# A change to a kernel

A Trainium2 kernel in raw Bass. Each change is traced through the code before it is run; then its result is given, and at the end why.

## The inputs

From the reference program:

~~~python
kernel_name = 'mk_prb_d1_jaxref_r4_9d34b8'
_drawn_inputs = setup_inputs
def setup_inputs(seed: int=0):
    np.random.seed(seed)
    _w = jnp.asarray
    def _L0_attn_setup():
        import jax, jax.numpy as jnp
        import numpy as np
        B, L, C, H, W = (4, 1024, 256, 16, 128)
        D = C // H
        STRIDE = W // 2
        def _local_attention(x, w_qkv, b_qkv, w_out, b_out):
            b, l, c = x.shape
            pad = -l % W
            x = jnp.pad(x, ((0, 0), (0, pad), (0, 0)))
            lp = l + pad
            qkv = (x @ w_qkv + b_qkv).reshape(b, lp, 3, H, D).transpose(2, 0, 3, 1, 4)
            q, k, v = (qkv[0], qkv[1], qkv[2])
            nw = (lp - W) // STRIDE + 1
            idx = jnp.arange(nw)[:, None] * STRIDE + jnp.arange(W)[None, :]
            qw = q[:, :, idx, :]
            kw = k[:, :, idx, :]
            vw = v[:, :, idx, :]
            scores = jnp.einsum('bhnqd,bhnkd->bhnqk', qw, kw) / jnp.sqrt(jnp.float32(D))
            probs = jax.nn.softmax(scores, axis=-1)
            ow = jnp.einsum('bhnqk,bhnkd->bhnqd', probs, vw)
            o = ow.transpose(0, 2, 3, 1, 4).reshape(b, nw * W, c)
            o = o @ w_out + b_out
            return o[:, :l, :]
        key = jax.random.key(seed)
        k0, k1, k2 = jax.random.split(key, 3)
        s = 0.02
        return {'x': jax.random.normal(k0, (B, L, C), jnp.float32), 'w_qkv': jax.random.normal(k1, (C, 3 * C), jnp.float32) * s, 'b_qkv': jnp.zeros((3 * C,), jnp.float32), 'w_out': jax.random.normal(k2, (C, C), jnp.float32) * s, 'b_out': jnp.zeros((C,), jnp.float32)}
    _L0_attn_in = _L0_attn_setup()
    def _L0_ffn_setup():
        import jax, jax.numpy as jnp
        import numpy as np
        TOP_K = 2
        key = jax.random.key(seed)
        k1, k2, k3, k4 = jax.random.split(key, 4)
        B, T, D, H, E = (2, 512, 256, 512, 8)
        x = jax.random.normal(k1, (B, T, D), dtype=jnp.float32)
        w12 = jax.random.normal(k2, (E, 2 * H, D), dtype=jnp.float32) * D ** (-0.5)
        w3 = jax.random.normal(k3, (E, D, H), dtype=jnp.float32) * H ** (-0.5)
        gate_w = jax.random.normal(k4, (E, D), dtype=jnp.float32) * D ** (-0.5)
        return {'x': x, 'w12': w12, 'w3': w3, 'gate_w': gate_w}
    _L0_ffn_in = _L0_ffn_setup()
    _d = {'L0_attn_x': _L0_attn_in['x'], 'L0_attn_w_qkv': _L0_attn_in['w_qkv'], 'L0_attn_b_qkv': _L0_attn_in['b_qkv'], 'L0_attn_w_out': _L0_attn_in['w_out'], 'L0_attn_b_out': _L0_attn_in['b_out'], 'L0_ffn_w12': _L0_ffn_in['w12'], 'L0_ffn_w3': _L0_ffn_in['w3'], 'L0_ffn_gate_w': _L0_ffn_in['gate_w']}
    _x0 = _d['L0_attn_x']
    _d['L0_attn_x'] = jax.random.normal(jax.random.fold_in(jax.random.key(seed), 1), (8, 512, 256), dtype=_x0.dtype)
    del _x0
    return _d
def setup_inputs(seed=0):
    import zlib
    import numpy as np
    out = dict(_drawn_inputs(seed))
    spreads = {'L0_attn_b_qkv': (0.0, 0.285), 'L0_attn_b_out': (0.0, 0.1)}
    factors = {'L0_attn_w_qkv': 7.014}
    for name, (base, spread) in spreads.items():
        noise = np.random.default_rng([zlib.crc32(name.encode()), seed]).standard_normal(out[name].shape)
        drawn = base * np.exp(spread * noise) if base else spread * noise
        out[name] = jnp.asarray(drawn.astype(out[name].dtype))
    for name, factor in factors.items():
        out[name] = (out[name] * factor).astype(out[name].dtype)
    return out
~~~

## The kernel

This version passes the check below. Parts that the changes do not touch are left out, as marked.

~~~python
from contextlib import ExitStack
import concourse.bass as bass
from concourse import mybir
F32 = mybir.dt.float32
BF16 = mybir.dt.bfloat16
F32R = mybir.dt.float32r
I32 = mybir.dt.int32
U32 = mybir.dt.uint32
ALU = mybir.AluOpType
ACT = mybir.ActivationFunctionType
AX_X = mybir.AxisListType.X
AX_XY = mybir.AxisListType.XY
P = 128
B, L, D = 8, 512, 256
NC_D = D // P
TB = L // P
NT = B * TB
H, HD = 16, 16
WIN, STRIDE = 128, 64
NWIN = L // WIN
SPAN = STRIDE * (NWIN - 1) + WIN
HH = H // 2
UNITS = 2 * NWIN
HQ = HH // 2
SCALE = float(HD) ** -0.5
E, FH = 8, 512
# ... lines 27 to 31 left out
EARLY = 4
FIRST_EXPERTS = 1
LATE = 6
PLACES_POOL = (0, 0, 8, 16)
PLACES_ACT = 24
PLACES_EACH = 4
PLACES_FROM = PLACES_POOL[-1] + PLACES_ACT
LAST = B - 1
MAP_UNIT = 2
EXACT_UP = 4
DOWN_ORDER = (3, 4, 0, 1, 2, 5, 6, 7)
DOWN_AT = (0, 1, 4, 6, 8)
BY_DVE_ALONE = 2
EXTRA = 2
OWN = 3
LATER = {4: 2, 5: 0, 6: 1}
FIRST_LATER = min(LATER)
WU, WD = NC_D * 2 * FH, FC * D
WE = WU + WD
EPS = 1e-5
BANK = 512
FAR = -3.0e38
ROUND = 1.5 * 2.0 ** 23
GROUPS = ((0, 3), (3, 2), (5, 1))
NLEV = 6
STK = NLEV * HD
DEEP = STK + 2 * HH
BLOCKS = (0, 2, 1, 3)
CHUNKS = 4
NPART = 3
# ... lines 62 to 67 stand in the diff
        self.n = start
    def add(self, k=1):
        self.n += k
        return self.n
    def now(self, less=0):
        return self.n - less
def wait_some(eng, sem, value):
    if not (isinstance(value, int) and value == 0):
        eng.wait_ge(sem, value)
def layer(nc, x, wqkv, bqk, bv, wout, bout, gate, wexp, out):
    with ExitStack() as ctx:
        def sb(name, shape, dt=F32):
            return ctx.enter_context(nc.sbuf_tensor(name, shape, dt))
        def shared(name, shape, dt):
            with nc.sbuf_tensor(name, shape, dt) as buffer:
                return buffer
        def sem(name):
            return ctx.enter_context(nc.semaphore(name))
        xn_dram = nc.dram_tensor("xn_scratch", (B * L, D), F32, kind="Internal").ap()
        ys_dram = nc.dram_tensor("ys_scratch", (DUMP_ROW + SLOT_TILES * P, D), F32, kind="Internal").ap()
        pd_dram = nc.dram_tensor("parts_scratch", (B, 2, 2, NLEV, P, SPAN), BF16, kind="Internal").ap()
        xt_dram = nc.dram_tensor("xt_scratch", (B, P, NC_D, SPAN), F32, kind="Internal").ap()
# ... lines 90 to 97 left out
        stack = H * SPAN // 2
        DOWN_HIGH = shared_behind(stack, "DOWN_HIGH", [P, E, FC * D], F32R)
        QALL = sb("QS", [P, 2, H, SPAN], BF16)
        QS = QALL[0:STK]
        BETWEEN = sb("BETWEEN", [P, E * FC * D - 2 * stack])
        KS = sb("KS", [DEEP, 2, H, SPAN], BF16)[:, ::-1]
        HOT = sb("HOT", [DEEP, HH], BF16)[STK:DEEP]
        EJ = sb("EJ", [1, XS_TILES], I32)[:]
        XTS = shared("XTS", [P, 2, 2, NC_D, P], F32R)
        HTS = shared_behind(4 * D, "HTS", [P, 2, FC, P], F32R)
        WORK = sb("WORK", [P, 4928])
        VW = sb("VW", [P, NWIN, HH, 3 * HD])
        WQKV = sb("WQKV", [P, NC_D, 3 * D])
# ... lines 111 to 117 left out
        SMALL = sb("SMALL", [P, 4 + HH])
        BQK, MNEG = SMALL[:, 0:4], SMALL[:, 4:4 + HH]
        MH = sb("MH", [P, 2, 2 * HH], BF16)
# ... lines 121 to 123 left out
        nq = 4 * SPAN // 2
        PARTS = WORK[:, 0:NPART * nq].bitcast(BF16).rearrange("p (l k t) -> p l k t", l=NPART, k=4)
        at = NPART * nq
        REST = WORK[:, at:at + SPAN]
        at += SPAN
        XNT = WORK[:, at:at + NC_D * SPAN].rearrange("p (c t) -> p c t", c=NC_D)
        at += NC_D * SPAN
        PT = WORK[:, at:at + 4 * BANK].rearrange("p (r n) -> p r n", r=4)
        assert at + 4 * BANK <= 4928
        at = 0
        def work(n):
            nonlocal at
            at += n
            assert at <= 4928
            return WORK[:, at - n:at]
# ... lines 139 to 141 left out
        assert at <= NPART * nq + SPAN
        at = NPART * nq + 3 * SPAN + 2 * BANK
        HID = work(2 * FH).rearrange("p (b n) -> p b n", b=2)
        YS = (SIDE[:], OTS[:].rearrange("p c n -> p (c n)"))
        at = 0
        def temp(n, dt=F32):
            nonlocal at
            at += n
            assert at <= E * WE
            v = WALL[:, at - n:at]
            return v if dt == F32 else v.bitcast(dt)
        at = EARLY * WE
# ... lines 154 to 167 left out
        assert at <= LATE * WE
        at = LATE * WE
# ... lines 170 to 196 left out
        spare = QALL[:, 1].rearrange("p h t -> p (h t)")[:, 0:2 * n].bitcast(F32)
# ... lines 198 to 201 left out
        MAP = temp(2 * XS_TILES).rearrange("p (v j) -> p v j", v=2)
# ... lines 203 to 205 left out
        def values_of(n):
            return VW[:, n].rearrange("p h (k d) -> p k h d", k=3)[:, 0:3:2]
        def values_in(bk):
            return bk.rearrange("p (k h d) -> p k h d", k=2, d=HD)
# ... lines 210 to 212 left out
        PS = ctx.enter_context(nc.psum_tensor("PS", [P, 8 * BANK], F32))
        def bank(k, n=1):
# ... lines 215 to 218 left out
        O_BANK, T_BANK, W_BANK, R_BANK = bank(4), bank(5), bank(6), bank(7)
        SHIFT_ROW = T_BANK[STK:DEEP, 0:P // 2].bitcast(BF16)
        TOK_BANK = (bank(5), bank(6))
        FIRST_BANK = (bank(2), bank(3), bank(0), bank(1))
        FIRST_VALUES = (bank(4), bank(7))
# ... lines 224 to 233 left out
        std_ready = sem("std_ready")
        xn_ready = sem("xn_ready")
        tok_full, tok_free = sem("tok_full"), sem("tok_free")
        first_full = sem("first_full")
        values_taken = sem("values_taken")
        temps_done = sem("temps_done")
        xt_out = [None] + [sem(f"xt_out{b}") for b in range(1, B)]
        gates_full, gates_taken = sem("gates_full"), sem("gates_taken")
        xnt_in = sem("xnt_in")
        bv_ready = sem("bv_ready")
        hot_made = sem("hot_made")
        mask_ready = sem("mask_ready")
        ranks_full, ranks_taken = sem("ranks_full"), sem("ranks_taken")
        gap_ready = sem("gap_ready")
        e2_ready = sem("e2_ready")
        bases_ready = sem("bases_ready")
        xn_out = sem("xn_out")
        early_done = sem("early_done")
        tiles_ready = sem("tiles_ready")
        places_made, tags_made = sem("places_made"), sem("tags_made")
# ... lines 254 to 260 stand in the diff
        o_full, o_free = sem("o_full"), sem("o_free")
        sides_ready, recip_ready, turned_ready = sem("sides_ready"), sem("recip_ready"), sem("turned_ready")
        own_scaled, later_scaled = sem("own_scaled"), sem("later_scaled")
        own_ready, later_ready = sem("own_ready"), sem("later_ready")
        r_full, r_free = sem("r_full"), sem("r_free")
        part0_ready = sem("part0_ready")
        parts_ready = sem("parts_ready")
        parts_out = [sem(f"parts_out{blk}") for blk in range(4)]
        stack_in = [[sem(f"stack_in{par}_{half}") for half in range(2)] for par in range(2)]
        scored = sem("scored")
        weights_in = sem("weights_in")
        phase_done = sem("phase_done")
        y_stored = sem("y_stored")
        xs_in = [sem("xs_in0"), sem("xs_in1")]
        xt_full, xt_high, xt_free = sem("xt_full"), sem("xt_high"), sem("xt_free")
        rows_out = sem("rows_out")
        high_ready = [sem("high_ready0"), sem("high_ready1")]
        low_ready = [sem("low_ready0"), sem("low_ready1")]
        h1_full, silu_ready = sem("h1_full"), sem("silu_ready")
        h2_full, hid_done = sem("h2_full"), sem("hid_done")
        ht_full, ht_high, ht_free = sem("ht_full"), sem("ht_high"), sem("ht_free")
# ... lines 282 to 291 left out
        def counts():
            return {k: Count() for k in ("T", "W", "S", "ST", "O", "R", "PV", "NB", "QK")}
# ... lines 294 to 296 left out
        def weights_of(eng, j, half):
            at = eng.value_load(EJ[0:1, bass.ds(j, 1)], min_val=0, max_val=E - 1) * WE
            return WALL[:, bass.ds(at, 2 * NC_D * FH)].rearrange("p (c h n) -> p c h n", c=NC_D, h=2)[:, :, half, :]
# ... lines 300 to 305 left out
        def _(sp):
            xv = x.rearrange("(t p) d -> p t d", p=P)
            for g in range(4):
                sp.dma_start(XN[:, 8 * g:8 * g + 8, :], xv[:, 8 * g:8 * g + 8, :]).then_inc(x_in[g], 16)
            nv = xn_dram.rearrange("(t p) d -> p t d", p=P)
            def store_xn(g):
                sp.wait_ge(xn_ready, 8 * g + 8)
                sp.dma_start(nv[:, 8 * g:8 * g + 8, :], XN[:, 8 * g:8 * g + 8, :]).then_inc(xn_out, 16)
            def store_xt(src):
                sp.wait_ge(tok_free, 2 * src + 2)
                sp.dma_start(xt_dram[src], XT[src][:, :, 0:SPAN]).then_inc(xt_out[src], 16)
            def outs(nb, half):
                for n in (2 * half, 2 * half + 1):
                    blk = BLOCKS[n]
                    sp.wait_ge(parts_ready, nb * 4 + n + 1)
                    to = pd_dram[nb, blk // 2, blk % 2].rearrange("l p t -> p l t")
                    if blk < 2:
                        for l, (row, rows) in enumerate(GROUPS):
                            sp.dma_start(to[:, row:row + rows, :],
                                         PARTS[:, l:l + 1, blk, :].to_broadcast([P, rows, SPAN])
                                         ).then_inc(parts_out[blk], 16)
                    else:
                        sp.dma_start(to[:, 0:NPART, :], PARTS[:, :, blk, :]).then_inc(parts_out[blk], 16)
            def backs(nb, par, half):
                for blk in BLOCKS[2 * half:2 * half + 2]:
                    of = pd_dram[nb, blk // 2, half].rearrange("l (d h) t -> (l d) (h t)", h=HH)
                    sp.wait_ge(parts_out[blk], PARTS_OUT[blk // 2] * (nb + 1))
                    stack = (QS, KS)[blk // 2][0:STK, par, half * HH:(half + 1) * HH]
                    if blk < 2:
                        sp.dma_start(stack, of).then_inc(stack_in[par][half], 16)
                    else:
                        for row, rows in GROUPS:
                            sp.dma_start(stack[HD * row:HD * (row + rows)], of[0:HD * rows]
                                         ).then_inc(stack_in[par][half], 16)
            store_xn(0)
            store_xn(1)
            outs(0, 0)
            outs(0, 1)
            backs(0, 0, 0)
            backs(0, 0, 1)
            store_xt(1)
            store_xt(2)
# ... lines 348 to 354 stand in the diff
            store_xn(2)
            for src in range(4, B - 1):
                store_xt(src)
            store_xn(3)
            store_xt(B - 1)
            for src in range(2, B):
                sp.wait_ge(xt_out[src], 16)
            rv = rows_dram.rearrange("(t p) d -> p t d", p=P)
            ov = out.rearrange("(t p) d -> p t d", p=P)
            def load_experts(first, last):
                for e in range(first, last):
                    n = WE // CHUNKS
                    for c in range(CHUNKS):
                        w = slice(e * WE + c * n, e * WE + (c + 1) * n)
                        sp.dma_start(WALL[:, w], wexp[:, w]).then_inc(weights_in if e < LATE else late_in, 16)
            yv = ys_dram[0:DUMP_ROW].rearrange("(k t p) d -> p t k d", k=2, p=P)
            def rest(b):
                t = slice(b * TB, (b + 1) * TB)
                sp.dma_start(XR[:, t, :], xv[:, t, :]).then_inc(rest_in[b], 16)
                for k in range(2):
                    sp.dma_start(YG[:, t, k, :], yv[:, t, k, :]).then_inc(rest_in[b], 16)
            def rows_back(b):
                t = slice(b * TB, (b + 1) * TB)
                sp.dma_start(XN[:, t, :], rv[:, t, :]).then_inc(rows_in[b], 16)
                rest(b)
            def begin(b):
                if b:
                    sp.wait_ge(probs_ready, 2 * UNITS * b + 2)
# ... lines 383 to 385 left out
            def send(b):
                sp.wait_ge(r_free, b * NWIN + (NWIN + 1))
                t = slice(b * TB, (b + 1) * TB)
                sp.dma_start(ov[:, t, :], XN[:, t, :]).then_inc(out_done, 16)
            def keep(b):
                sp.wait_ge(r_free, (b + 1) * NWIN + 1)
                t = slice(b * TB, (b + 1) * TB)
                sp.dma_start(rv[:, t, :], XN[:, t, :]).then_inc(rows_out, 16)
            begin(0)
            load_experts(FIRST_EXPERTS, EARLY - 1)
            sp.wait_ge(early_done, 1)
# ... lines 397 to 399 left out
            sp.wait_ge(map_done, 1)
# ... lines 401 to 404 left out
            sp.wait_ge(rows_out, 16 * EXTRA)
            sp.wait_ge(y_stored, 1)
            sp.dma_start(KS[STK:DEEP, 1], KS[STK:DEEP, 0]).then_inc(hot_back, 16)
            def send_later(n, b):
                sp.wait_ge(later_ready, (n + 1) * TB)
                t = slice(b * TB, (b + 1) * TB)
                sp.dma_start(ov[:, t, :], XR[:, t, :]).then_inc(out_done, 16)
# ... lines 412 to 427 left out
            for n in range(NWIN):
                sp.wait_ge(r_free, LAST * NWIN + n + 2)
                t = LAST * TB + n
                sp.dma_start(ov[:, t, :], XN[:, t, :]).then_inc(out_done, 16)
            sp.wait_ge(out_done, 16 * (B - 1 + NWIN))
        @block.gpsimd
        def _(pool):
# ... lines 435 to 448 left out
            for part in range(2):
                one(pool.affine_select(out=HOT, in_=HOT, compare_op=ALU.not_equal, fill=1.0, base=-HH * part,
                                       pattern=[[-1, HH]], channel_multiplier=1))
# ... lines 452 to 480 left out
            def make_places(part):
                for i in range(PLACES_POOL[part], PLACES_POOL[part + 1]):
# ... lines 483 to 490 left out
            def combine(t, first, ready):
# ... lines 492 to 494 left out
                pool.tensor_tensor(out=total, in0=total, in1=YG[:, t, 1, :], op=ALU.add).then_inc(ready, 1)
# ... lines 496 to 499 left out
            def later(b, n):
# ... lines 501 to 505 left out
                else:
                    pool.wait_ge(r_free, src * NWIN + n + 2)
                combine(src * TB + n, XN[:, src * TB + n, :], later_ready)
            def find_slots():
# ... lines 510 to 512 left out
                for k, one_hot in enumerate((OH1, OH2)):
# ... lines 514 to 560 left out
            for b in range(EXTRA, B):
                for n in range(NWIN):
# ... lines 563 to 566 left out
                    if b * NWIN + n < B * NWIN - 1:
                        divide(b * NWIN + n)
            pool.wait_ge(sides_ready, 2 * B * NWIN)
            pool.wait_ge(r_full, B * NWIN - 1)
            for k in range(NC_D):
                pool.wait_ge(recip_ready, B * NWIN + k)
# ... lines 573 to 575 left out
        def _(act):
            c = counts()
            act.dma_start(WQKV[:], wqkv).then_inc(consts_in, 16)
# ... lines 579 to 587 left out
            def take_sqrt(g):
                act.wait_ge(var_ready, g + 1)
                act.activation(STD[:, 8 * g:8 * g + 8], VAR[:, 8 * g:8 * g + 8], ACT.Sqrt).then_inc(std_ready, 1)
            def take_part(blk, bk, full, n):
                wait_some(act, parts_out[blk], PARTS_OUT[blk // 2] * ((c["NB"].add() - 1) // 4))
                act.wait_ge(full, n)
                act.activation(PARTS[:, 0, blk, :], bk[:, 0:SPAN], ACT.Identity,
                               bias=BQK[:, blk:blk + 1]).then_inc(part0_ready, 1)
            def load_expert(e):
                n = WE // CHUNKS
                for c in range(CHUNKS):
                    w = slice(e * WE + c * n, e * WE + (c + 1) * n)
                    act.dma_start(WALL[:, w], wexp[:, w]).then_inc(weights_in, 16)
            def hot_rows(par, half):
                act.activation(KS[STK:DEEP, par, half * HH:(half + 1) * HH, :],
                               HOT.unsqueeze(2).to_broadcast([2 * HH, HH, SPAN]), ACT.Copy).then_inc(hot_made, 1)
            act.wait_ge(consts_made, HOT_MADE)
            hot_rows(0, 0)
            take_sqrt(0)
            hot_rows(0, 1)
# ... lines 608 to 616 stand in the diff
            for i in range(NT // 2):
                if i % 3 == 0 and i // 3 < FIRST_EXPERTS:
                    act.wait_ge(x_in[3], 16)
                    load_expert(i // 3)
                b = 2 * i // TB
                act.wait_ge(tok_full, i + 1)
                act.activation(XT[b][:, :, i % 2 * 2 * P:(i % 2 + 1) * 2 * P],
                               TOK_BANK[i % 2].rearrange("p (c n) -> p c n", c=NC_D), ACT.Copy).then_inc(tok_free, 1)
                if i == 1:
# ... lines 626 to 633 stand in the diff
                if i % 2 == 0 and i >= 4:
                    take_gates(i // 2 - 2)
            take_gates(B - 2)
            take_gates(B - 1)
            def take_shift(par, u):
                n, half = u // 2, u % 2
                to = QALL[STK:DEEP, par, half * HH:(half + 1) * HH, n * STRIDE:n * STRIDE + WIN]
                act.wait_ge(t_full, c["T"].add())
                act.activation(to, SHIFT_ROW.unsqueeze(1).to_broadcast([2 * HH, HH, WIN]), ACT.Copy
                               ).then_inc(t_free, 1)
            def exps(u, q):
                act.wait_ge(st_full, c["ST"].add())
                act.activation(PT[:, 2 * (u % 2) + q, :], ST_BANK[q], ACT.Exp, scale=SCALE).then_inc(probs_ready, 1)
            def sides():
                n = c["O"].add()
                act.wait_ge(o_full, n)
                wait_some(act, turned_ready, n - 1)
                act.activation(SIDE[:], O_SUMS, ACT.Copy).then_inc(sides_ready, 1)
                act.activation(DENS, O_COUNTS, ACT.Copy).then_inc(sides_ready, 1)
                act.wait_ge(sides_ready, 2 * n)
                act.sem_inc(o_free, 1)
            def scale(t, src, ready):
                act.wait_ge(rest_in[src], 48)
                for k in range(2):
                    act.activation(YG[:, t, k, :], YG[:, t, k, :], ACT.Copy, scale=PW[:, k, t:t + 1]).then_inc(ready, 1)
            def part_of_places(i):
                lo = PLACES_POOL[-1] + i * PLACES_EACH
                if i == 0:
                    act.wait_ge(tiles_ready, 2)
                for s in range(lo, lo + PLACES_EACH):
                    act.activation(place(s), LANE, ACT.Abs, bias=LESS[:, s:s + 1]).then_inc(apart, 1)
                act.wait_ge(apart, (i + 1) * PLACES_EACH)
                at = lo if lo < PLACES_A else lo - PLACES_A
                of = (PLACE_A if lo < PLACES_A else PLACE_B)[:, at:at + PLACES_EACH, :]
                act.activation(of, of, ACT.Relu, bias=ONE8[:, 0:1], scale=-1.0).then_inc(act_places, 1)
            def batch(b):
                last = b == LAST
                for u in range(UNITS):
                    if not (last and u == UNITS - 1) and not (b == EXTRA and u == 0):
# ... lines 673 to 680 stand in the diff
                        scale(b * TB + u // 2, b, own_scaled)
                    if b == 0 and u == 1:
                        act.wait_ge(gap_ready, 2)
                        act.activation(E2, PA, ACT.Exp).then_inc(e2_ready, 1)
                        act.wait_ge(xn_out, 64)
                    if u % 2 == 1:
                        if b == EXTRA and u == 1:
# ... lines 688 to 694 stand in the diff
                    if UNITS - 4 <= b * UNITS + u < UNITS + 2:
                        part_of_places(b * UNITS + u - UNITS + 4)
            def bring_table(of):
                act.activation(PROBE, BQK[:, 0:1], of)
            bring_table(ACT.Exp)
            take_shift(0, 0)
            act.wait_ge(xt_out[1], 16)
            act.wait_ge(xt_out[2], 16)
            exps(0, 0)
            exps(0, 1)
            for stage in range(2):
                if stage == 0:
                    for b in range(EXTRA):
                        batch(b)
                    take_shift(EXTRA % 2, 1)
                else:
                    for b in range(EXTRA, B):
                        batch(b)
                    break
                def high_part(j, k, half, used=None):
# ... lines 715 to 717 left out
                    act.activation(WS[:, 1 - k, half, 0], weights, ACT.Copy
# ... lines 719 to 723 left out
                act.wait_ge(probs_ready, c["ST"].now() + 2)
# ... lines 725 to 727 left out
                def take_ht(j):
                    act.wait_ge(ht_full, j + 1)
                    act.activation(HTS[:, 0], bank(6).rearrange("p (c n) -> p c n", c=FC), ACT.Copy
                                   ).then_inc(ht_high, 1)
                def take_exact_xt(j, k):
                    act.wait_ge(xt_full, j + 1)
                    act.activation(EXACT_XTS[:, k], bank(4 + k)[:, 0:D].rearrange("p (c n) -> p c n", c=NC_D),
                                   ACT.Copy).then_inc(xt_free, 1)
                def take_xt(j, k):
                    act.wait_ge(xt_full, j + 1)
                    act.activation(XTS[:, k, 0], bank(4 + k)[:, 0:D].rearrange("p (c n) -> p c n", c=NC_D),
                                   ACT.Copy).then_inc(xt_high, 1)
                def take_y(j, k, stored):
                    act.wait_ge(y_full, j + 1)
                    wait_some(act, y_out[k], 16 * stored)
                    act.activation(YS[k], bank(7)[:, 0:D], ACT.Copy).then_inc(ys_ready, 1)
                def high_down(n):
# ... lines 745 to 747 left out
                    act.activation(DOWN_HIGH[:, e], WALL[:, e * WE + WU:(e + 1) * WE], ACT.Copy
# ... lines 749 to 792 left out
        def _(dve):
# ... lines 794 to 806 left out
            for s in (r_free, w_free, ys_ready):
# ... lines 808 to 811 left out
            def variance(g):
                lo, hi = 8 * g, 8 * g + 8
                dve.wait_ge(x_in[g], 16)
                for t in range(lo, hi):
                    dve.bn_stats(out=STAT[:, t, :], in_=XN[:, t, :]).then_inc(dve_step, 1)
                    step.add()
                dve.wait_ge(dve_step, step.now())
                me, mo = STAT[:, lo:hi, 1], STAT[:, lo:hi, 4]
                ve, vo = STAT[:, lo:hi, 2], STAT[:, lo:hi, 5]
                mean, var, dif, tmp = MEAN[:, lo:hi], VAR[:, lo:hi], DIF[:, lo:hi], TMP[:, lo:hi]
# ... lines 822 to 832 left out
            def normalise(g):
                lo, hi = 8 * g, 8 * g + 8
                rs, var, tmp = RS[:, lo:hi], VAR[:, lo:hi], TMP[:, lo:hi]
                dve.wait_ge(std_ready, g + 1)
                link(dve.reciprocal(out=rs, in_=STD[:, lo:hi]))
# ... lines 838 to 841 left out
                for t in range(lo, hi):
# ... lines 843 to 846 left out
            def split(n, first=False):
                blk = BLOCKS[n]
                wait_some(dve, parts_ready, c["QK"].now())
                dve.wait_ge(part0_ready, c["QK"].add())
                dve.wait_ge(*((first_full, n + 1) if first else (w_full, c["W"].add())))
                bk = FIRST_BANK[blk] if first else W_BANK
                rest = dve.scalar_tensor_tensor(out=REST, in0=bk[:, 0:SPAN], scalar=BQK[:, blk:blk + 1],
# ... lines 854 to 856 left out
                else:
                    rest.then_inc(w_free, 1)
                    dve.wait_ge(w_free, c["W"].now() + 1)
# ... lines 860 to 919 left out
            def take_max():
                k = c["S"].now() % 2
                wait_some(dve, mh_ready, c["S"].now())
                dve.wait_ge(s_full, c["S"].add())
                red(MNEG, S_BANKS.rearrange("p (h k) -> p h k", k=WIN), ALU.max, negate=True).then_inc(s_free, 1)
                dve.wait_ge(s_free, c["S"].now())
                link(dve.tensor_copy(MH[:, k, 0:HH], MNEG))
                tt(MH[:, k, HH:2 * HH], MNEG, MH[:, k, 0:HH], ALU.subtract).then_inc(mh_ready, 1)
# ... lines 928 to 962 left out
            def take_map():
# ... lines 964 to 966 left out
                hi, lo = MAP[:, 0, :], MAP[:, 1, :]
                link(dve.scalar_tensor_tensor(out=MA, in0=hi, scalar=float(P), in1=lo, op0=ALU.mult, op1=ALU.add))
                link(ts(MB, hi, 0.0, float(P), ALU.is_gt, ALU.mult))
                link(tt(MA, MA, MB, ALU.subtract))
                link(ts(MB, hi, float(NT), float(B * L), ALU.is_gt, ALU.mult))
                link(tt(MB, MA, MB, ALU.subtract))
                link(dve.scalar_tensor_tensor(out=MAP[:, 1, :], in0=hi, scalar=0.0, in1=DUMP, op0=ALU.is_equal,
# ... lines 974 to 989 left out
            def batch(b, first=None):
                last = b == LAST
                pending = b and not ends(b - 1)
                for u in range(UNITS):
                    if not last and u < 4:
                        split(u)
                    if not (last and u >= UNITS - 3):
# ... lines 997 to 999 left out
                    if first == 0:
# ... lines 1001 to 1009 left out
                            dve.wait_ge(tiles_ready, 2)
                        if u >= 4:
                            tags(u - 4)
                        if u == UNITS - 1:
                            tags(4)
                    if first == 1:
                        if u < 2:
                            tags(5 + u)
                        if u == 0:
                            places()
                        if u == 1:
                            tags(7)
                        if u == MAP_UNIT:
                            take_map()
                            finish_map()
                    if b == 0 and u == 3:
                        dve.wait_ge(xn_out, 64)
                    if u == 1 and pending:
                        project(b - 1, NWIN - 1)
                    if last and u == UNITS - 1:
                        invert_last()
# ... lines 1031 to 1037 stand in the diff
                        for n in range(*DOWN_AT[0:2]):
                            low_down(n)
                    project(b, NWIN - 1)
            for stage in range(2):
                if stage == 0:
                    for b in range(EXTRA):
                        batch(b, first=b)
                else:
                    for b in range(EXTRA, B):
                        batch(b)
                    break
                dve.wait_ge(r_free, c["R"].now() + 1)
                def hidden(j, k):
                    dve.wait_ge(silu_ready, j + 3)
                    dve.wait_ge(h2_full, j + 1)
                    tt(HID[:, k, :], HID[:, k, :], bank(2 * k + 1), ALU.mult).then_inc(hid_done, 1)
                def low_xt(j, k):
                    dve.wait_ge(xt_high, j + 1 - EXACT_UP)
                    tt(XTS[:, k, 1], bank(4 + k)[:, 0:D].rearrange("p (c n) -> p c n", c=NC_D),
                       XTS[:, k, 0].bitcast(F32), ALU.subtract).then_inc(xt_free, 1)
                def low_ht(j):
# ... lines 1059 to 1077 left out
                        low_xt(j + 2, k)
                        low_part(dve, j + 2, k, 1)
                with dve.Fori(EXACT_UP // 2, SLOT_TILES // 2) as i:
                    for k in range(2):
                        j = 2 * i + k
                        low_ht(j)
                        low_part(dve, j + 2, k, 0)
                        hidden(j + 1, 1 - k)
                        low_xt(j + 2, k)
                        low_part(dve, j + 2, k, 1)
                low_ht(SLOT_TILES - 1)
                dve.wait_ge(low_ready[1], XS_TILES - EXACT_UP)
                dve.sem_inc(phase_done, 1)
                dve.wait_ge(phase_done, 3)
        @block.tensor
        def _(pe):
            c = counts()
            def mm(o, a, b, start=True, stop=True):
                return pe.matmul(o, a, b, start=start, stop=stop)
            def project_block(o, blk, xt, full):
                for ch in range(NC_D):
# ... lines 1099 to 1106 stand in the diff
            def turn_pair(i):
                pe.wait_ge(xn_ready, 2 * i + 2)
                if i > 1:
                    pe.wait_ge(tok_free, i - 1)
                for ch in range(NC_D):
                    for k in range(2):
                        last = pe.transpose(TOK_BANK[i % 2][:, (2 * ch + k) * P:(2 * ch + k + 1) * P],
                                            XN[:, 2 * i + k, ch * P:(ch + 1) * P], IDF[:])
                last.then_inc(tok_full, 1)
# ... lines 1116 to 1122 stand in the diff
                                  XT[b][:, ch, j * P:(j + 1) * P], ch == 0, ch == NC_D - 1)
                last.then_inc(gates_full, 1)
            def turn_gates(b):
                pe.wait_ge(gates_taken, b + 1)
                to = G_BANK.rearrange("p (b j e) -> p b j e", b=B, j=TB)[:, b]
                mm(to, GTS[:, b % 2, :], IDF[:].rearrange("p (j e) -> p j e", j=TB)[:, :, 0:E]).then_inc(scored, 1)
            for i in range(NT // 2):
                turn_pair(i)
                if i == 1:
                    pe.wait_ge(gate_in, 16)
                    pe.wait_ge(consts_in, 80)
# ... lines 1134 to 1140 stand in the diff
                if i % 2 == 1 and i >= 3:
                    gates(i // 2 - 1)
            turn_gates(B - 2)
            gates(B - 1)
            pe.wait_ge(bv_ready, NC_D)
            for ch in range(NC_D):
                last = mm(BV_BANK, BVB[:, ch, :], WOUT[:, ch, :], ch == 0, ch == NC_D - 1)
            turn_gates(B - 1)
            def queries_keys(blk):
                pe.wait_ge(w_free, c["W"].now() + 1)
# ... lines 1151 to 1158 stand in the diff
                mm(bank(7)[:, 0:NT * E], BEFORE, MASK.rearrange("p t e -> p (t e)"))
                mm(bank(7)[:, NT * E:2 * NT * E], ONES, MASK.rearrange("p t e -> p (t e)")).then_inc(ranks_full, 1)
            def scores(par, u):
                n, half = u // 2, u % 2
                wait_some(pe, s_free, c["S"].now())
                w = slice(n * STRIDE, n * STRIDE + WIN)
                for h in range(HH):
                    last = mm(S_BANKS[:, h * WIN:(h + 1) * WIN], QS[:, par, half * HH + h, w],
                              KS[0:STK, par, half * HH + h, w])
                last.then_inc(s_full, 1)
                c["S"].add()
            def shift_row():
                g = c["T"].now()
                pe.wait_ge(mh_ready, g + 1)
                wait_some(pe, t_free, g)
                pe.transpose(SHIFT_ROW, MH[:, g % 2, :], IDB).then_inc(t_full, 1)
                c["T"].add()
            def shifted(par, u):
                n, half = u // 2, u % 2
                w = slice(n * STRIDE, n * STRIDE + WIN)
                pe.wait_ge(t_free, c["ST"].now() // 2 + 1)
                for q in range(2):
                    pe.wait_ge(probs_ready, c["ST"].now() + 1)
# ... lines 1182 to 1188 stand in the diff
                n, half = u // 2, u % 2
                if half == 0:
                    pe.wait_ge(o_free, c["O"].now() + 1)
                pe.wait_ge(probs_ready, 2 * c["PV"].now() + 4)
                c["PV"].add()
                cols = slice(half * HD, half * HD + 2 * HD)
                for kind in range(2):
                    for h in range(HH):
                        group, chunk = h % HQ, h // HQ
                        at = kind * D + chunk * P
                        last = mm(O_BANK[group * GROUP:(group + 1) * GROUP, at:at + P],
                                  UNIT[:, cols] if kind else VW[:, n, h, cols],
                                  PT[:, 2 * (u % 2) + chunk, group * WIN:(group + 1) * WIN],
                                  half == 0 and kind == 0 and chunk == 0, half == 1 and kind == 1 and chunk == 1)
                if half:
                    last.then_inc(o_full, 1)
                    c["O"].add()
            def project():
                pe.wait_ge(turned_ready, c["R"].now() + 1)
                pe.wait_ge(r_free, c["R"].now() + 1)
                for ch in range(NC_D):
                    if c["R"].now() == B * NWIN - 1 and ch:
                        pe.wait_ge(turned_ready, B * NWIN + ch)
                    last = mm(R_BANK[:, 0:D], OTS[:, ch, :], WOUT[:, ch, :], ch == 0, ch == NC_D - 1)
# ... lines 1213 to 1219 left out
            scores(0, 1)
            shift_row()
            scores(0, 2)
            shift_row()
            shifted(0, 0)
            def slot_map():
                pe.wait_ge(r_free, c["R"].now() + 1)
                pe.wait_ge(places_made, KT - PLACES_ACT)
                pe.wait_ge(act_places, PLACES_ACT // PLACES_EACH)
                for q in range(8):
                    pe.wait_ge(tags_made, 2 * q + 2)
                    for s in range(q * PIECE, (q + 1) * PIECE):
                        last = mm(MAP_BANK, place(s), TAG[:, s, :, :].rearrange("p v j -> p (v j)"),
                                  s == 0, s == KT - 1)
                last.then_inc(map_full, 1)
            def batch(b, first=None):
                par, last, ends = b % 2, b == LAST, b in (EXTRA - 1, LAST)
                for u in range(UNITS):
                    if not last:
                        if u == 0:
# ... lines 1240 to 1246 stand in the diff
                    elif not last:
                        k = u + 3 - UNITS
                        if k < 2:
                            pe.wait_ge(stack_in[1 - par][k], STACK_IN * ((b + 1) // 2 + 1))
                        scores(1 - par, k)
                    weighted(u)
                    if u < UNITS - 1:
                        shifted(par, u + 1)
                    elif not last:
                        if b == EXTRA:
                            pe.wait_ge(hot_back, 16)
                        shifted(1 - par, 0)
                    if not (last and u >= UNITS - 2):
                        shift_row()
                    if first == 0 and u == 1:
                        ranks()
                    if first == 0 and u == 3:
                        pe.wait_ge(ranks_taken, 1)
                    if first == 1 and u == MAP_UNIT:
                        slot_map()
# ... lines 1267 to 1272 left out
            for stage in range(2):
# ... lines 1274 to 1280 left out
                pe.wait_ge(r_full, c["R"].now())
                pe.wait_ge(o_free, c["O"].now() + 1)
                pe.wait_ge(t_free, c["T"].now())
                pe.wait_ge(w_free, c["W"].now() + 1)
                pe.wait_ge(s_free, c["S"].now())
                pe.wait_ge(probs_ready, c["ST"].now() + 2)
# ... lines 1287 to 1289 left out
                def tokens(j, k):
                    pe.wait_ge(xs_in[k], (j - k) * 8 + 16)
                    pe.wait_ge(xt_free, j + 1)
                    for ch in range(NC_D):
                        last = pe.transpose(bank(4 + k)[:, ch * P:(ch + 1) * P], XS[:, k, ch * P:(ch + 1) * P], IDF[:])
                    last.then_inc(xt_full, 1)
                def up(j, k, half):
                    full, free = ((h1_full, silu_ready), (h2_full, hid_done))[half]
# ... lines 1298 to 1302 left out
                    for ch in range(NC_D):
                        for lx, lw in ((0, 0), (0, 1), (1, 0)):
                            last = mm(bank(2 * k + half), XTS[:, k, lx, ch, :],
                                      WS[:, 1 - k, half, lw, ch, :], n == 0, n == 3 * NC_D - 1)
                            n += 1
                    last.then_inc(full, 1)
# ... lines 1309 to 1314 left out
                def exact_up(j, k, half, e):
                    full, free = ((h1_full, silu_ready), (h2_full, hid_done))[half]
# ... lines 1317 to 1319 left out
                    for ch in range(NC_D):
                        last = mm(bank(2 * k + half), EXACT_XTS[:, k, ch],
                                  WALL[:, bass.ds(e * WE + (2 * ch + half) * FH, FH)], ch == 0, ch == NC_D - 1)
                    last.then_inc(full, 1)
                high_parts = DOWN_HIGH[:].rearrange("p e n -> p (e n)")
                def down(j, e):
# ... lines 1326 to 1328 left out
                    for f in range(FC):
                        high = high_parts[:, bass.ds(e * WD + f * D, D)]
                        for part, of in ((0, high), (1, high), (0, DOWN_LOW[:, bass.ds(e * WE + f * D, D)])):
                            last = mm(bank(7)[:, 0:D], HTS[:, part, f, :], of, n == 0, n == 3 * FC - 1)
# ... lines 1333 to 1341 left out
                pe.wait_ge(r_free, c["R"].now() + 1)
# ... lines 1343 to 1376 left out
def kernel(**inputs):
# ... lines 1378 to 1383 left out
    def by_lane(w):
        return np.swapaxes(w.reshape(*w.shape[:-1], 4, HH, HD), -1, -2).reshape(w.shape)
# ... lines 1386 to 1406 left out
~~~

## The check

Each version is built for the chip and then run in the instruction-level simulator with its race detector on. The run must end, and the outputs must be finite and agree with the reference within bounds. A version can fail by a data race, a semaphore race, a deadlock, NaN or inf, wrong values, a read of memory that it has not written, or a refusal by the build. The simulator fills memory that was never written with NaN and refuses most reads of bytes that still belong to an earlier tile. The race detector takes semaphore waits and drains, with what follows from them, as order. Queue order serves between TensorE's matmuls and transposes, except in the row-tile case below; on another engine it does not order a compute instruction's write after an earlier compute instruction's read, whatever the distance. It also counts as data races, when nothing orders them, two engines on one PSUM bank and 32-partition quadrant, reads included; two matmuls from different row tiles of one tiling mode into one bank and quadrant; and two Pool instructions in which different Q7 cores both read or both write the same 16 partitions, the cores being counted from each operand's start partition. A wait on an engine's compute instruction covers its earlier compute instructions. Most reads of SBUF or PSUM bytes last written under another tensor's name are refused, padding included.

## Change 1, to the kernel above

~~~diff
--- before.py
+++ after.py
@@ -62,6 +62,9 @@
 STACK_IN = (1 + len(GROUPS)) * 16
 PARTS_OUT = (len(GROUPS) * 16, 16)
 GROUP = 32
+VBLOCKS = -(-SPAN // P)
+BLOCK_USES = 4 + VBLOCKS
+VTAKES = (((0, 0, P), (1, STRIDE, P)), ((2, 0, P), (1, 0, STRIDE)), ((3, STRIDE, P),), ((3, 0, STRIDE),))
 PLACES_A = 36
 class Count:
     def __init__(self, start=0):
@@ -254,7 +257,7 @@
         apart, act_places = sem("apart"), sem("act_places")
         map_full, map_taken, map_done = sem("map_full"), sem("map_taken"), sem("map_done")
         t_full, t_free = sem("t_full"), sem("t_free")
-        w_full, w_free = sem("w_full"), sem("w_free")
+        w_full, w_free, block_taken = sem("w_full"), sem("w_free"), sem("block_taken")
         s_full, s_free = sem("s_full"), sem("s_free")
         mh_ready = sem("mh_ready")
         st_full, probs_ready = sem("st_full"), sem("probs_ready")
@@ -348,7 +351,7 @@
             store_xt(3)
             def load_tokens(b, first=False):
                 if not first:
-                    sp.wait_ge(w_full, b * 8)
+                    sp.wait_ge(w_full, b * BLOCK_USES)
                 sp.dma_start(XNT, xt_dram[b + 1]).then_inc(xnt_in, 16)
             sp.wait_ge(xt_out[1], 16)
             load_tokens(0, True)
@@ -608,9 +611,11 @@
             take_sqrt(1)
             hot_rows(1, 0)
             hot_rows(1, 1)
-            def take_values(n, bk, full, ready):
+            def take_values(i, bk, full, ready):
                 act.wait_ge(full[0], full[1])
-                act.activation(values_of(n), values_in(bk), ACT.Copy).then_inc(ready, 1)
+                for n, lo, hi in VTAKES[i]:
+                    last = act.activation(values_of(n)[lo:hi], values_in(bk)[lo:hi], ACT.Copy)
+                last.then_inc(ready, 1)
             def take_gates(b):
                 act.wait_ge(gates_full, b + 1)
                 act.activation(GTS[:, b % 2, :], GT_BANK[:, b % 2, :], ACT.Copy).then_inc(gates_taken, 1)
@@ -626,8 +631,8 @@
                     act.wait_ge(consts_in, 80)
                     for n, blk in enumerate(BLOCKS):
                         take_part(blk, FIRST_BANK[blk], first_full, n + 1)
-                    for n in range(NWIN):
-                        take_values(n, FIRST_VALUES[n // 2][:, n % 2 * D:(n % 2 + 1) * D], (first_full, 6 + n // 2 * 2),
+                    for take, n in enumerate((0, 1, 1, 2)):
+                        take_values(take, FIRST_VALUES[n // 2][:, n % 2 * D:(n % 2 + 1) * D], (first_full, 6 + n // 2),
                                     values_taken)
                 if i in (3, 10):
                     take_sqrt(2 + i // 10)
@@ -673,8 +678,10 @@
                         take_shift((b + (u + 1) // UNITS) % 2, (u + 1) % UNITS)
                     if not last and u < 4:
                         take_part(BLOCKS[u], W_BANK, w_full, c["W"].add())
-                    elif not last and u < UNITS - 1:
-                        take_values(u - 4, W_BANK[:, 0:D], (w_full, c["W"].add()), w_free)
+                    elif not last and u == 4:
+                        take_values(0, W_BANK[:, 0:D], (w_full, c["W"].add()), w_free)
+                    elif not last and u == UNITS - 2:
+                        take_values(1, W_BANK[:, 0:D], (w_full, c["W"].add()), block_taken)
                     if b in LATER and u % 2 == 0:
                         scale(LATER[b] * TB + u // 2, LATER[b], later_scaled)
                     if b >= OWN and u % 2 == 1:
@@ -688,7 +695,8 @@
                             act.wait_ge(y_stored, 1)
                         sides()
                     if u == UNITS - 1 and not last:
-                        take_values(NWIN - 1, W_BANK[:, 0:D], (w_full, c["W"].add()), w_free)
+                        take_values(2, W_BANK[:, 0:D], (w_full, c["W"].now()), w_free)
+                        take_values(3, W_BANK[:, D:2 * D], (w_full, c["W"].add()), w_free)
                     if not (last and u == UNITS - 1):
                         exps((u + 1) % UNITS, 0)
                         exps((u + 1) % UNITS, 1)
@@ -1031,7 +1039,7 @@
                     if u % 2 == 1 and u > 1:
                         project(b, u // 2 - 1)
                 if not last:
-                    c["W"].add(NWIN)
+                    c["W"].add(VBLOCKS)
                 if ends(b):
                     if not last:
                         invert()
@@ -1099,8 +1107,9 @@
                     last = mm(o, WQKV[:, ch, blk * P:(blk + 1) * P], xt[:, ch, 0:SPAN], ch == 0, ch == NC_D - 1)
                 last.then_inc(full, 1)
             def project_values(o, n, xt, full):
+                rows = min(P, SPAN - n * P)
                 for ch in range(NC_D):
-                    last = mm(o, xt[:, ch, n * STRIDE:n * STRIDE + WIN], WQKV[:, ch, 2 * D:3 * D],
+                    last = mm(o[0:rows], xt[:, ch, n * P:n * P + rows], WQKV[:, ch, 2 * D:3 * D],
                               ch == 0, ch == NC_D - 1)
                 last.then_inc(full, 1)
             pe.wait_ge(consts_made, IDENTITY_MADE)
@@ -1116,7 +1125,7 @@
             def gates(b):
                 pe.wait_ge(tok_free, 2 * b + 2)
                 if b == 0:
-                    pe.wait_ge(values_taken, NWIN)
+                    pe.wait_ge(values_taken, len(VTAKES))
                 for ch in range(NC_D):
                     for j in range(TB):
                         last = mm(GT_BANK[j * GROUP:(j + 1) * GROUP, b % 2, :], GW[:, ch, :],
@@ -1134,7 +1143,7 @@
                     pe.wait_ge(tok_free, 2)
                     for blk in BLOCKS:
                         project_block(FIRST_BANK[blk][:, 0:SPAN], blk, XT[0], first_full)
-                    for n in range(NWIN):
+                    for n in range(VBLOCKS):
                         project_values(FIRST_VALUES[n // 2][:, n % 2 * D:(n % 2 + 1) * D], n, XT[0], first_full)
                 if i % 2 == 1 and i >= 5:
                     turn_gates(i // 2 - 2)
@@ -1151,8 +1160,9 @@
                 project_block(W_BANK[:, 0:SPAN], blk, XNT, w_full)
                 c["W"].add()
             def values(n):
-                pe.wait_ge(w_free, c["W"].now() + 1)
-                project_values(W_BANK[:, 0:D], n, XNT, w_full)
+                last = n == VBLOCKS - 1
+                pe.wait_ge(w_free, c["W"].now() + (0 if last else 1))
+                project_values(W_BANK[:, D:2 * D] if last else W_BANK[:, 0:D], n, XNT, w_full)
                 c["W"].add()
             def ranks():
                 pe.wait_ge(mask_ready, 2)
@@ -1182,7 +1192,14 @@
                     for hq in range(HQ):
                         h = q * HQ + hq
                         o = ST_BANK[q][:, hq * WIN:(hq + 1) * WIN]
-                        last = mm(o, KS[:, par, half * HH + h, w], QALL[0:DEEP, par, half * HH + h, w])
+                        moving = QALL[0:DEEP, par, half * HH + h, w]
+                        if n % 2 == 0:
+                            last = mm(o, KS[:, par, half * HH + h, w], moving)
+                        else:
+                            for part in range(2):
+                                at = (n + 1 - part) * STRIDE
+                                last = mm(o[part * STRIDE:(part + 1) * STRIDE],
+                                          KS[:, par, half * HH + h, at:at + STRIDE], moving)
                     last.then_inc(st_full, 1)
                     c["ST"].add()
             def weighted(u):
@@ -1240,7 +1257,7 @@
                             pe.wait_ge(xnt_in, b * 16 + 16)
                         if u < 4:
                             queries_keys(BLOCKS[u])
-                        else:
+                        elif u < BLOCK_USES:
                             values(u - 4)
                     if u < UNITS - 3:
                         scores(par, u + 3)
~~~

### Trace

1. The diff, hunk by hunk.
- Constants: `VBLOCKS`, `BLOCK_USES`, `VTAKES`.
- New semaphore `block_taken`.
- `load_tokens` waits `w_full` at `b * BLOCK_USES`.
- `take_values` copies row ranges of a block into windows of `VW`.
- First value takes: `first_full`, banks 4 and 7.
- ACT batch: take 0 at u=4, take 1 at u=6.
- ACT u=7: takes 2 and 3, from `W_BANK[:, 0:D]` and `W_BANK[:, D:2*D]`.
- DVE: `c["W"].add(VBLOCKS)`.
- `project_values`: blocks of 128 tokens, the last one shorter.
- `gates`: `values_taken` at `len(VTAKES)`.
- PE first projections: `VBLOCKS` trips.
- PE `values`: last block in the high half of the bank, with a smaller wait.
- `shifted`: two 64-column matmuls for odd windows.
- PE batch: `elif u < BLOCK_USES`.

2. Constants. NWIN=4, SPAN=64*3+128=320, so VBLOCKS=3 (128, 128 and 64 rows) and BLOCK_USES=7. Blocks hold tokens 0..127, 128..255 and 256..319. Window 0 is block 0 and window 2 is block 1. Window 1 gets rows 64..127 from block 0 (tokens 64..127) and rows 0..63 from block 1 (tokens 128..191). Window 3 gets rows 64..127 from block 1 (192..255) and rows 0..63 from block 2 (256..319). Odd windows therefore hold their keys with the halves swapped.

3. Do the transposed scores swap the same way? For n=1, part 0 writes `o[0:64]` from keys at 128, part 1 writes `o[64:128]` from keys at 64. For n=3 the starts are 256 and 192, and 256+64=320 stays inside. The rows of `PT` and `VW` match, and the sum over keys does not depend on their order. The maximum in `scores` is over all keys too. Outputs start at partitions 0 and 64, legal column positions, and both parts contract over the same DEEP=112 rows, hence one row tile. Each group is one starting matmul in its own quadrants. `st_full` rides on the later part; the Trainium skill (TensorE page) says MATMULs complete in program order. Values agree.

4. First projections. `first_full` reaches 4 after the query/key blocks, then 5, 6, 7. Block 0 goes to bank 4 columns 0..255, block 1 to bank 4 columns 256..511, block 2 to bank 7 rows 0..63. The takes wait at 6, 6, 6, 7 (`6 + n // 2`, n=0,1,1,2). Value 6 covers both writes to bank 4; take 3 reads only `[0:64]` of bank 7, all written. `values_taken` rises once per take, 4 in all, as `gates(0)` asks. Each increment sits on the last activation and covers the earlier one.

5. `VW` overwrites. Could take 0 overwrite window 1 while PE reads it? ACT waits for `values(0)`, which PE issues at u=4 after `weighted(3)`. Take 1 writes window 2 but waits only for `values(1)`, issued at PE u=5 before `weighted(5)`. However ACT ran `sides()` at u=5, waiting `o_full` = 4b+3, given by `weighted(5)`. That closes it. Takes 2 and 3 follow `sides()` at u=7, which waits for `weighted(7)`. The next reader, `weighted(0)` of batch b+1, waits `probs_ready` at 16(b+1)+4, from exps placed after those takes. All closed.

6. Counts of W in batch 0. PE uses the bank 7 times. `w_full` is 1..4 for queries/keys, 5, 6, 7 for values. ACT waits 5 at u=4, 6 at u=6, then `now()`=6 and `add()`=7 at u=7. DVE adds 4 and 3. `w_free` starts at 1, as the PE waits of `now() + 1` require, rises 4 by DVE, 1 by take 0, 2 by takes 2 and 3: again 7 per batch. The next `queries_keys` waits 8, met only after both final takes. `load_tokens(1)` waits `w_full` 7, the last read of XNT. No deadlock and no drift.

7. Does anything order the last block's write against take 1's read of the same bank? `values(2)` at PE u=6 runs `pe.wait_ge(w_free, c["W"].now() + (0 if last else 1))` with W=6, hence `w_free` ≥ 6. That was already demanded by `values(1)` (W=5, 5+1). It says only that take 0 is done. It then writes `W_BANK[:, D:2*D]` rows 0..63, quadrants 0 and 1 of bank 6.
Take 1 at ACT u=6 reads `W_BANK[:, 0:D]` in all rows after `w_full` ≥ 6, given by `values(1)` at PE u=5. It increments `block_taken`. No line of the diff waits on `block_taken`, and the name is new, so unchanged lines cannot.

8. Might other waits put take 1 before `values(2)`? Just before it PE runs, at the end of u=5, `shifted(par, 6)`: `t_free` ≥ 7, from `take_shift` of unit 6 in ACT u=5, and `probs_ready` ≥ 13 and 14, from the exps of unit 5 in ACT u=4. Then `shift_row` for unit 7 waits `t_free` ≥ 7 and `mh_ready` ≥ 8. The latter comes from DVE's `take_max` of unit 7. Omitted DVE lines cannot sensibly tie that maximum to ACT's take 1: ACT's own u=6 begins with `take_shift` of unit 7, which waits `t_full` ≥ 8, given by that very `shift_row`. Take 1 stands after it in the ACT queue, so such a tie would be a cycle. Hence `shift_row(7)` precedes take 1, and take 1 cannot be a precondition of it. `values(2)` adds only the stale `w_free` wait.

9. Might take 1 instead be ordered after `values(2)`? ACT's waits up to that point are `st_full` for unit 6, `o_full` 3, `t_full` 8 and `w_full` 6, all given by PE instructions before `values(2)`. `turned_ready` inside `sides()` at u=5 concerns an earlier window. So neither order holds: after `shift_row(7)` PE may write bank 6 while ACT reads it. Disjoint columns do not help; the Trainium skill (PSUM page) says TensorE writes and ScalarE reads collide per bank and quadrant even at disjoint columns.

10. Takes 2 and 3 at u=7 follow `o_full` of `weighted(7)`, which is after `values(2)`, so those are clean. `values(2)` itself clears written-bits of the bank, not data, so block 1's values remain; the fault is access overlap, not wrong sums.

11. Forecast. Layout, counts and `VW` reuse hold. The unordered pair of `values(2)` and take 1 on bank 6, quadrants 0 and 1, arises already in batch 0 and depends on no schedule for the detector. A data race through a PSUM bank conflict is expected first.

Verdict before the run: it fails with a data race (chance of passing: 4 in 100).

### Result

The version failed with a data race.

~~~text
PsumBankConflict: PSUM bank conflict (core 0): Activation READ(PS) and the earlier PE WRITE(PS) both use PSUM bank 6, partitions 0-31, and nothing orders them: the earlier instruction is PE instruction #428 and engine Activation is only synchronized with PE instructions through #424.
Prior Instruction I-4634 :  PE Matmult out=[dt.float32@PS_set+3328:[[4096, 64], [1, 256]]] in=[dt.float32@WQKV_set+1280:[[1536, 128], [1, 256]], dt.float32@WORK_set+2816:[[4928, 128], [1, 64]]] start_tensor_calc=False stop_tensor_calc=True tile_size=(128, 64) tile_position=(0, 0)  update:S[w_full]++1
Current Instruction I-1625 : ACT Activation wait:S[w_full]>=6 out=[dt.float32@VW_set+768:[[1536, 128], [32, 2], [48, 8], [1, 16]]] in=[dt.float32@PS_set+3072:[[4096, 128], [1, 256]], 0, 1, 0] func=ActivationFunctionType.Copy 
~~~

## Trying a fix

Step 7 found this. The PE write at `PS_set+3328` is `values(2)` into `W_BANK[:, D:2 * D]`; the ACT read at `PS_set+3072`, waiting `w_full` >= 6, is take 1. PE instruction #428 can be made to follow that read. A wait by PE on the unused `block_taken` supplies the order.

~~~diff
--- before.py
+++ after.py
@@ -1162,5 +1162,8 @@
             def values(n):
                 last = n == VBLOCKS - 1
-                pe.wait_ge(w_free, c["W"].now() + (0 if last else 1))
+                if last:
+                    pe.wait_ge(block_taken, c["W"].now() // BLOCK_USES + 1)
+                else:
+                    pe.wait_ge(w_free, c["W"].now() + 1)
                 project_values(W_BANK[:, D:2 * D] if last else W_BANK[:, 0:D], n, XNT, w_full)
                 c["W"].add()
~~~

At the last block `c["W"].now()` is 7b+6, so the wait is b+1, the number of takes 1 up to that batch. Take 0 precedes take 1 on ACT, so dropping the stale `w_free` wait loses nothing. Take 1 needs only PE work through u=5, hence no cycle among printed lines. Takes 2 and 3 follow `weighted(7)`. The remaining risk is a fault later in the run, such as the split odd-window scores or a left-out line. Chance of passing: 88 in 100.

The patched version passed the check.

The run confirms the patched order in the simulator; it was not run on a chip. The patch cures the fault: `values(2)` now waits for take 1 of its own batch, through a count of b+1. It gives up the overlap of that PSUM write with take 1, while the three value blocks, the upper half of the bank and the split odd-window scores stay. The printed code shows no other place to mend.

## Why change 1 failed

The rule is bank × 32-partition quadrant, stated by the check and by the Trainium skill's PSUM page; different columns do not matter. That page measured a TensorE write against a ScalarE read raising `PSUM_COLLISION` and corrupting reads, so an overlap would harm a chip (not run). In the original kernel each `values` write waited for `now() + 1`, so the preceding copy was complete before the bank was written again.

The trace in hindsight. The forecast was right. Step 7 decided it, and steps 8 and 9 excluded order in either direction through other semaphores. Recounting gives the same `t_full` 8, `probs_ready` 13 and 14, and the same total of seven `w_free` increments per batch. Step 8 leans on left-out DVE lines and step 9 on an incomplete list of ACT waits; the message settles both: it says that nothing orders the pair, and it names the PE write as the earlier access, so take 1 had not been a precondition of it. The pass of the patched version, which keeps the swapped key halves and the window copies, supports steps 3 to 6 in the simulator.

To carry over. When a change lets a PSUM write start one use earlier because its columns are free, check that waits still order it against every other engine's read or write in the same bank and 32-partition quadrant. A completion semaphore on which nothing waits orders nothing.
